# A change to a kernel

A Trainium2 kernel in Tile for eight cores. Each change is traced through the code before it is run; then its result is given, and at the end why.

## The inputs

From the reference program:

~~~python
kernel_name = 'mk_adaln_d1_jaxref_r8_dc744c'
~~~

The reference program's inputs, by name, type and shape, before any split over the cores:

~~~text
L0_attn_x: bfloat16 [16, 512, 128]
L0_attn_W_DKV: bfloat16 [128, 32]
L0_attn_W_UK: bfloat16 [32, 128]
L0_attn_W_UV: bfloat16 [32, 128]
L0_attn_W_UQ: bfloat16 [128, 128]
L0_attn_W_O: bfloat16 [128, 128]
L0_ffn_wqkv: bfloat16 [2, 128, 1536]
L0_ffn_q_scale: bfloat16 [2, 64]
L0_ffn_k_scale: bfloat16 [2, 64]
L0_ffn_wo: bfloat16 [2, 512, 128]
L0_ffn_ln_g: bfloat16 [2, 128]
L0_ffn_ln_b: bfloat16 [2, 128]
L0_ffn_w1: bfloat16 [2, 128, 682]
L0_ffn_b1: bfloat16 [2, 682]
L0_ffn_w2: bfloat16 [2, 341, 128]
L0_ffn_b2: bfloat16 [2, 128]
L0_c: bfloat16 [16, 128]
L0_wmod: bfloat16 [128, 768]
~~~

## The kernel

This version passes the check below. Parts that the changes do not touch are left out, as marked.

~~~python
import numpy as np
import ml_dtypes
from concourse import mybir
BF = mybir.dt.bfloat16
F32 = mybir.dt.float32
F16 = mybir.dt.float16
AF = mybir.ActivationFunctionType
ALU = mybir.AluOpType
MESH = ("core_a", "core_b", "hbm")
T = 512
HID = 341
CH = [(0, 128), (128, 128), (256, 85)]
def input_shard_spec():
    return {"L0_attn_x": (MESH, None, None), "L0_c": (MESH, None)}
def _tables():
    half = np.arange(0, 64, 2, dtype=np.float64)
    inv = 1.0 / 10000.0 ** (half / 64)
    t = np.arange(T, dtype=np.float64)
    fr = t[:, None] * inv[None, :]
    base = (half + 0.4 * 64) / (1.4 * 64)
    power = (t - T // 2) / 32.0
    sc = base[None, :] ** power[:, None]
    cos, sin = np.cos(fr), np.sin(fr)
    out = np.stack([np.tile(m.T, (4, 1)) for m in (cos * sc, sin * sc, cos / sc, sin / sc)], 1)
    return out.astype(np.float32).astype(ml_dtypes.bfloat16)
def _consts():
    eye = np.eye(128)
    cen = eye - 1.0 / 128
    mean = np.full((128, 128), 1.0 / 128)
    ones = np.ones((128, 128))
# ... lines 31 to 36 left out
    ind = np.zeros((128, 32))
    rep = np.zeros((128, 128))
    lom = np.zeros((128, 1))
# ... lines 40 to 46 left out
    am = np.zeros((64, 128))
    bm = np.zeros((64, 64))
    am[0, 0:63] = 1
    am0 = np.zeros((64, 128))
# ... lines 51 to 57 left out
    neg = np.concatenate([am, am0, bm], 1)
    neg = np.concatenate([neg, neg], 0)
    c = np.concatenate([eye, cen, mean, ones, headmask, onesz, ind, rep, neg, lom], 1)
    return c.astype(np.float32).astype(ml_dtypes.bfloat16)
def kernel(tc, ins, outs):
# ... lines 63 to 70 left out
    PS = bass.MemoryType.PSUM
    V = nc.vector
    A = nc.scalar
    G = nc.gpsimd
    PE = nc.tensor
    ctx = []
    def pool(**kw):
        p = tc.tile_pool(**kw)
        ctx.append(p)
        return p.__enter__()
    cp = pool(name="cp", bufs=1)
    wk = pool(name="wk", bufs=1)
    nc.scalar.preload_act_table_set("natural_log_exp_and_others")
    con = cp.tile([128, con_np.shape[1]], BF, name="con")
    xr = [cp.tile([128, 4, 128], BF, name=f"xr{b}") for b in range(2)]
    crow = cp.tile([2, 128], BF, name="crow")
    w_uq = cp.tile([128, 128], BF, name="w_uq")
    w_dkv4 = cp.tile([128, 4, 32], BF, name="w_dkv4")
    w_uk = cp.tile([32, 128], BF, name="w_uk")
    w_uv = cp.tile([32, 128], BF, name="w_uv")
    w_o = cp.tile([128, 128], BF, name="w_o")
    wmod = wk.tile([128, 4, T], BF, tag="u1", name="u", bufs=2)[:].rearrange("p i t -> p (i t)")[:, 0:768]
    tab = wk.tile([128, 4, T], BF, tag="bs1", name="bs", bufs=1)
    wraw = wk.tile([128, 4, T], BF, tag="a0", name="a", bufs=2)[:].rearrange("p (l n) t -> p l (n t)", l=2)
    wv = cp.tile([128, 2, 512], BF, name="wv")
    wo = cp.tile([128, 2, 4, 128], BF, name="wo")
    w1 = wk.tile([128, 4, T], BF, tag="a1", name="a", bufs=2)[:].rearrange("p i t -> p (i t)")[:, 0:1364].rearrange("p (l n) -> p l n", l=2)
    w2 = cp.tile([128, 2, 3, 128], BF, name="w2")
    vrow = cp.tile([26, 128], BF, name="vrow")
# ... lines 100 to 122 left out
    Vz = [cp.tile([128, 4, 16, 32], F16, name=f"Vz{b}") for b in range(2)]
# ... lines 124 to 127 left out
        qs, ks = ins["L0_ffn_q_scale"], ins["L0_ffn_k_scale"]
# ... lines 129 to 142 left out
    eye = con[:, 0:128]
    cen = con[:, 128:256]
    mean = con[:, 256:384]
    ones = con[:, 384:512]
    hmask = con[:, 512:528]
    onesz = con[:, 528:656]
    ind = con[:, 656:688]
    rep = con[:, 688:816]
    am = con[:, 816:944]
    am0 = con[:, 944:1072]
    eps = cp.tile([128, 2], F32, name="eps")
    V.memset(eps[:, 0:1], 1e-5)
    V.memset(eps[:, 1:2], 15.0 * float(np.log(2.0)))
    pa = tc.tile_pool(name="pa", bufs=6, space=PS)
    pac = tc.tile_pool(name="pac", bufs=1, space=PS)
    mpool = pa.__enter__()
    acc = pac.__enter__()
    cur = {0: (mpool, "m"), 1: (mpool, "m")}
    def ps(b, shape=(128, 512), dt=F32):
        p, tag = cur[b]
        return p.tile(list(shape), dt, tag=tag, name="m")
    def w(b, tag, shape, dt, bufs=1):
        return wk.tile(list(shape), dt, tag=f"{tag}{b}", name=tag, bufs=bufs)
    def ln(b, srcs, dst, gamma=None, beta=None):
        xc = ps(b)
        for n, src in enumerate(srcs):
            PE.matmul(xc[:, :], lhsT=cen, rhs=src, start=n == 0, stop=n == len(srcs) - 1)
        sq = w(b, "lnsq", [128, T], BF)
        A.activation(sq[:], xc[:, :], AF.Square)
        yield
        vr = ps(b)
        PE.matmul(vr[:, :], lhsT=mean, rhs=sq[:], start=True, stop=True)
        rs = w(b, "lnr", [128, T], F32)
# ... lines 176 to 184 left out
    xT = [cp.tile([128, T], BF, name=f"xT{b}") for b in range(2)]
    def xpose(b):
        p = ps(b, [128, 4, 128], BF)
        for c in range(4):
            PE.transpose(p[:, c, :], xr[b][:, c, :], eye)
        V.tensor_copy(out=xT[b][:].rearrange("f (p c) -> f p c", c=4), in_=p[:].rearrange("f c p -> f p c"))
    mod = cp.tile([128, 6, 2], F32, name="mod")
    gg = cp.tile([128, 2, 2], F32, name="gg")
    def modulation():
        vp = ps(0, [128, 2], BF)
        PE.transpose(vp[:, :], crow[:, :], con[0:2, 0:2])
        cc = cp.tile([128, 2], F32, name="cc")
        V.tensor_copy(out=cc[:], in_=vp[:, :])
        e1 = cp.tile([128, 2], F32, name="e1")
        A.activation(e1[:], cc[:], AF.Exp, scale=-1.0)
        V.tensor_scalar(out=e1[:], in0=e1[:], scalar1=1.0, scalar2=None, op0=ALU.add)
        V.reciprocal(e1[:], e1[:])
        sf = cp.tile([128, 2], F32, name="sf")
        V.tensor_tensor(out=sf[:], in0=e1[:], in1=cc[:], op=ALU.mult)
        sc = cp.tile([128, 3, 2], BF, name="sc")
        V.tensor_copy(out=sc[:, 0, :], in_=sf[:])
        V.tensor_tensor(out=sf[:], in0=sf[:], in1=sc[:, 0, :], op=ALU.subtract)
        V.tensor_copy(out=sc[:, 1, :], in_=sf[:])
        V.tensor_tensor(out=sf[:], in0=sf[:], in1=sc[:, 1, :], op=ALU.subtract)
        V.tensor_copy(out=sc[:, 2, :], in_=sf[:])
# ... lines 210 to 213 left out
        V.tensor_copy(out=mod[:], in_=mp[:, :, :])
        V.tensor_scalar(out=mod[:, 1:5:3, :], in0=mod[:, 1:5:3, :], scalar1=1.0, scalar2=None, op0=ALU.add)
    def gates():
        g1 = cp.tile([128, 2, 2], F32, name="g1")
        gr = mod[:, 2:6:3, :]
        V.tensor_scalar(out=g1[:], in0=gr, scalar1=0.0, scalar2=2.0, op0=ALU.is_ge, op1=ALU.mult)
        V.tensor_scalar(out=g1[:], in0=g1[:], scalar1=-1.0, scalar2=None, op0=ALU.add)
        V.tensor_tensor(out=gg[:], in0=gr, in1=g1[:], op=ALU.mult)
        V.tensor_scalar(out=gg[:], in0=gg[:], scalar1=0.25, scalar2=None, op0=ALU.max)
        V.tensor_tensor(out=gg[:], in0=gg[:], in1=g1[:], op=ALU.mult)
    wt = cp.tile([128, 512], F16, name="wt")
    def fold():
        V.tensor_copy(out=w_dkv4[:, 1:4, :], in_=w_dkv4[:, 0:1, :].broadcast_to([128, 3, 32]))
        tp = ps(0, [128, 128], BF)
        PE.transpose(tp[:, :], w_uq[:], eye)
        uqT = cp.tile([128, 128], BF, name="uqT")
        V.tensor_copy(out=uqT[:], in_=tp[:, :])
        tp = ps(0, [128, 32], BF)
        PE.transpose(tp[:, :], w_uk[:], con[0:32, 0:32])
        ukT = cp.tile([128, 32], BF, name="ukT")
        V.tensor_copy(out=ukT[:], in_=tp[:, :])
        ukx = cp.tile([128, 16, 32], BF, name="ukx")
        V.tensor_tensor(out=ukx[:], in0=ukT[:].unsqueeze(1).broadcast_to([128, 16, 32]),
                        in1=hmask.unsqueeze(2).broadcast_to([128, 16, 32]), op=ALU.mult)
        wtp = ps(0)
        PE.matmul(wtp[:, :], lhsT=uqT[:], rhs=ukx[:].rearrange("p h l -> p (h l)"), start=True, stop=True)
        V.tensor_copy(out=wt[:], in_=wtp[:, :])
    SC1 = 1.0 / float(np.sqrt(8.0))
    DS = 2.0 ** -30
    guard = {"on": False, "m": None, "ml": None}
    rmax = [cp.tile([128, T], F32, name=f"rmax{b}") for b in range(2)]
    pz = [cp.tile([128, T], BF, name=f"pz{b}") for b in range(2)]
    mine = [cp.tile([128, T + 16 * b], BF, name=f"mine{b}") for b in range(2)]
    c4s, qts, accs = [None, None], [None, None], [None, None]
    xs2 = [cp.tile([128, T], BF, name=f"x2{b}") for b in range(2)]
    xf = [cp.tile([128, T], F32, name=f"xf{b}") for b in range(2)]
    def prep(b):
        h = w(b, "hm", [128, 3, T], F16)[:, 0, :]
        yield from ln(b, [xT[b][:]], h[:], mod[:, 1, b:b + 1], mod[:, 0, b:b + 1])
        c4 = w(b, "xh", [128, T], F16)
        p = ps(b)
        PE.matmul(p[:, :], lhsT=w_dkv4[:].rearrange("p j l -> p (j l)"), rhs=h[:], start=True, stop=True)
        V.tensor_copy(out=c4[:], in_=p[:, :])
        yield
        qt = w(b, "oT", [128, 4, T], F16)
        for g in range(4):
            p = ps(b)
            PE.matmul(p[:, :], lhsT=wt[:, 128 * g:128 * g + 128], rhs=h[:], start=True, stop=True)
            if b == 0 and g % 2:
                A.activation(qt[:, g, :], p[:, :], AF.Copy)
            else:
                V.tensor_copy(out=qt[:, g, :], in_=p[:, :])
            yield
        p = ps(b, [128, 4, 128])
        for i in range(4):
            PE.matmul(p[:, i, :], lhsT=c4[0:32, 128 * i:128 * i + 128], rhs=w_uv[:], start=True, stop=True)
        src = p[:].rearrange("p i (g j d) -> p i g j d", g=4, j=4)
        for j in range(4):
            V.tensor_copy(out=Vz[b][:, :, j::4, 8 * j:8 * j + 8], in_=src[:, :, :, j, :])
        c4s[b], qts[b] = c4, qt
        yield
    hd = lambda r, j: (j + r) % 4 * 4 + j
# ... lines 276 to 281 left out
    NU = len(units)
    pts = {}
    def S(b, u):
        c4, qt = c4s[b], qts[b]
        banks = [ps(b) for j in range(4)]
# ... lines 287 to 297 left out
        tiles = []
        for j in range(4):
            pt = wk.tile([128, T], BF, tag="pt", name="pt", bufs=14)
# ... lines 301 to 310 left out
    def PV(b, u):
        if u == 0:
            accs[b] = [ps(1 - b) if guard["on"] else acc.tile([128, T], F32, tag=t, name=t) for t in ("nm", "dn")]
        for which in range(2):
            dst = accs[b][which]
            for m in range(len(units[u][0])):
                for j in range(4):
                    h, i, o = units[u][j][m]
                    g = h // 4
                    W = T - 128 * i
                    lhs = Vz[b][:, i, h, :] if which == 0 else onesz[:, 32 * j:32 * j + 32]
                    PE.matmul(dst[32 * g:32 * g + 32, 128 * i:T], lhsT=lhs, rhs=pts[b, u][j][:, o:o + W],
                              start=u == 0, stop=u == NU - 1, skip_group_check=True, tile_position=(0, 32 * g))
    def tail(b):
        nm, dn = accs[b]
        ld = w(b, "ld", [128, T], F32, bufs=2)
        o1 = w(b, "hm", [128, 3, T], F16)[:, 0, :]
        with tc.high_priority():
            A.activation(ld[:], dn[:, :], AF.Ln, scale=DS)
            A.activation(ld[:], ld[:], AF.Exp, scale=-1.0)
            V.scalar_tensor_tensor(out=o1[:], in0=nm[:, :], scalar=DS, in1=ld[:], op0=ALU.mult, op1=ALU.mult)
        if not guard["on"]:
            G.tensor_copy(out=rmax[b][:], in_=ld[:])
        yield
        yield
        p = ps(b)
        PE.matmul(p[:, :], lhsT=w_o[:], rhs=o1[:], start=True, stop=True)
        V.tensor_scalar(out=xs2[b][:], in0=p[:, :], scalar1=gg[:, 0, b:b + 1], scalar2=None, op0=ALU.mult)
        yield
        yield from ln(b, [xT[b][:], xs2[b][:]], xf[b][:], mod[:, 4, b:b + 1], mod[:, 3, b:b + 1])
    neg = cp.tile([128, T], BF, name="neg")
    vc = cp.tile([128, 26], F32, name="vc")
    tabl = [cp.tile([128, 8, T], BF, name=f"tab{l}") for l in range(2)]
    w1g = cp.tile([128, 2, 682], F16, name="w1g")
    b1c = cp.tile([128, 2, 6], F32, name="b1c")
    lbb = cp.tile([128, 2], BF, name="lbb")
    lom = cp.tile([128, 1], F32, name="lom")
    wqk = cp.tile([128, 2, 2, 512], BF, name="wqk")
    def ffn_consts():
        V.tensor_copy(out=neg[:].rearrange("p (w r) -> p w r", w=8), in_=con[:, 1072:1136].unsqueeze(1).broadcast_to([128, 8, 64]))
        V.tensor_copy(out=lom[:], in_=con[:, 1136:1137])
        vp = ps(0, [128, 26], BF)
        PE.transpose(vp[:, :], vrow[:, :], con[0:26, 0:26])
        V.tensor_copy(out=vc[:], in_=vp[:, :])
        yield
        for l in range(2):
            for n in range(2):
                for g in range(2):
                    o = 512 * n + 256 * g
                    V.tensor_copy(out=wqk[:, l, n, 256 * g:256 * g + 256].rearrange("p (h j d) -> p h j d", h=2, j=4),
                                  in_=wraw[:, l, o:o + 256].rearrange("p (j h d) -> p h j d", j=4, h=2))
            yield
        for l in range(2):
            for n in range(2):
                for h in range(2):
                    c = 4 * n + 2 * h + l
                    V.tensor_scalar(out=tabl[l][:, 4 * n + h, :], in0=tab[:, 2 * n, :], scalar1=vc[:, c:c + 1], scalar2=None, op0=ALU.mult)
                    c = 4 * n + 2 * (1 - h) + l
                    V.tensor_scalar(out=tabl[l][:, 4 * n + 2 + h, :], in0=tab[:, 2 * n + 1, :], scalar1=vc[:, c:c + 1], scalar2=2.0 * h - 1.0, op0=ALU.mult, op1=ALU.mult)
                yield
        V.tensor_copy(out=lbb[:], in_=vc[:, 10:12])
        bp = ps(0, [128, 2, 6])
        V.memset(b1c[:], 0.0)
        for l in range(2):
            V.tensor_scalar(out=w1g[:, l, :], in0=w1[:, l, :], scalar1=vc[:, 8 + l:9 + l], scalar2=None, op0=ALU.mult)
            for g in range(2):
                for k, (o, n) in enumerate(CH):
                    PE.matmul(bp[0:n, l, 3 * g + k:3 * g + k + 1], lhsT=w1[:, l, g * HID + o:g * HID + o + n], rhs=lbb[:, l:l + 1], start=True, stop=True)
            for n0, n1, k0, k1 in ((0, 128, 0, 2), (0, 85, 2, 3)):
                v = lambda t: t[:].rearrange("p l (g k) -> p l g k", g=2)[n0:n1, l, :, k0:k1]
                vv = vc[:, 14:26].rearrange("p (l g k) -> p l g k", l=2, g=2)[n0:n1, l, :, k0:k1]
                V.tensor_tensor(out=v(b1c), in0=v(bp), in1=vv, op=ALU.add)
            yield
    def drive(*gens):
        gens = [g for g in gens]
        while gens:
            for g in list(gens):
                try:
                    next(g)
                except StopIteration:
                    gens.remove(g)
    def seq(*gens):
        for g in gens:
            yield from g
    KP, V1, V2 = [], [], []
    hsT = [cp.tile([128, T], F16, name=f"hs{b}") for b in range(2)]
    for b in range(2):
        G.memset(hsT[b][64:128, 0:1], 0.0)
    for b in range(2):
        V1.append(cp.tile([128, 4, T], F16, name=f"V1{b}"))
        V2.append(Vz[b][:].rearrange("p i h m -> p i (h m)"))
        t = cp.tile([128, 4, 64 + T], BF, name=f"KP{b}")
        for i in range(4):
            G.memset(t[:, i, 0:64], 0.0)
        KP.append(t)
    def shift(src, dst):
        A.activation(dst[0:64, :], src[0:64, :], AF.Copy)
        V.tensor_copy(out=dst[64:128, 1:T], in_=src[64:128, 0:T - 1])
    mode = {"dve": True}
    def evac(dst, src):
        if mode["dve"]:
            V.tensor_copy(out=dst, in_=src)
        else:
            A.activation(dst, src, AF.Copy)
    scr = nc.dram_tensor("row_max", [2, 64, 128], BF, kind="Internal")
    scrl = nc.dram_tensor("row_max_local", [2, 64, 64], BF, kind="Internal")
    def attn_max(b):
        c4, qt = c4s[b], qts[b]
        mx = w(b, "nf", [128, T], F32)[:, 0:64]
        for h in range(16):
            j, g = h % 4, h // 4
            r = slice(32 * j, 32 * j + 32)
            for qi in range(4):
                n = 128 * (qi + 1)
                p = ps(b)
                PE.matmul(p[:, 0:n], lhsT=qt[r, g, 128 * qi:n], rhs=c4[r, 0:n], start=True, stop=True)
                sb = w(b, "lnr", [128, T], F32)
                A.activation(sb[:, 0:n], p[:, 0:n], AF.Copy)
                G.affine_select(out=sb[:, n - 128:n], in_=sb[:, n - 128:n], pattern=[[-1, 128]], compare_op=ALU.is_ge, fill=-1e30, base=0, channel_multiplier=1)
                V.tensor_reduce(out=mx[:, 4 * h + qi:4 * h + qi + 1], in_=sb[:, 0:n], op=ALU.max, axis=mybir.AxisListType.X)
        mb = w(b, "nh", [128, T], BF)[:, 0:64]
        V.tensor_scalar(out=mb, in0=mx, scalar1=-1.0, scalar2=None, op0=ALU.mult)
        tp = ps(b, [64, 128], BF)
        PE.transpose(tp[:, :], mb, eye)
        mt = w(b, "nr", [128, T], BF)[0:64, 0:128]
        V.tensor_copy(out=mt, in_=tp[:, :])
        nc.sync.dma_start(out=scr[b, :, :], in_=mt)
        rows = w(b, "bs", [128, 4, T], BF)
        for j in range(4):
            nc.sync.dma_start(out=rows[32 * j:32 * j + 1, :, :], in_=scr[b, :, :].rearrange("(g j q) f -> j g (q f)", g=4, j=4)[j:j + 1])
        guard["m"] = rows
    def local_max(b, q):
        mx = w(b, "nf", [128, T], F32)[:, 0:64]
        for i in range(4):
            for e in range(2):
                r = slice(64 * e, 64 * e + 64)
                for hf in range(2):
                    p = ps(b)
                    PE.matmul(p[0:64, :], lhsT=neg[r, 0:64], rhs=am[r, :].unsqueeze(1).broadcast_to([64, 4, 128]), start=True, stop=False, skip_group_check=True)
                    if hf == 0:
                        PE.matmul(p[0:64, 0:128], lhsT=neg[r, 0:64], rhs=am0[r, :], start=False, stop=False, skip_group_check=True)
                    rj = slice(64 * e + 32 * (i % 2), 64 * e + 32 * (i % 2) + 32)
                    for k in range(4):
                        v = 4 * hf + k
                        for t in (i // 2 * 2, i // 2 * 2 + 1):
                            PE.matmul(p[0:64, 128 * k:128 * k + 128], lhsT=q[rj, t, 64 * v:64 * v + 64], rhs=KP[b][rj, t, 64 * v:64 * v + 128], start=False, stop=True, skip_group_check=True)
                    c = 8 * (2 * i + e) + 4 * hf
                    V.tensor_reduce(out=mx[0:64, c:c + 4], in_=p[0:64, :].rearrange("p (k f) -> p k f", k=4), op=ALU.max, axis=mybir.AxisListType.X)
        mb = w(b, "nh", [128, T], BF)[:, 0:64]
        V.tensor_scalar(out=mb[0:64, :], in0=mx[0:64, :], scalar1=-1.0, scalar2=None, op0=ALU.mult)
        tp = ps(b, [64, 64], BF)
        PE.transpose(tp[:, :], mb[0:64, :], con[0:64, 0:64])
        mt = w(b, "nr", [128, T], BF)[0:64, 0:128]
        V.tensor_copy(out=mt[:, 0:64], in_=tp[:, :])
        nc.sync.dma_start(out=scrl[b, :, :], in_=mt[:, 0:64])
        rows = w(b, "bs", [128, 4, T], BF)
        for j in range(4):
            nc.sync.dma_start(out=rows[32 * j:32 * j + 1, :, :], in_=scrl[b, :, :].rearrange("(i e v) f -> e i (v f)", i=4, e=2)[j // 2:j // 2 + 1])
        guard["ml"] = rows
    def local(b, l):
        hs = hsT[b]
        shift(xf[b][:], hs[:])
        yield
        if l == 0:
            G.memset(V2[b][0:64, 0, :], 0.0)
        ts = []
        sqs = []
        for n in range(2):
            a = w(b, "a", [128, 4, T], BF, bufs=2)
            bs = w(b, "bs", [128, 4, T], BF)
            for i in range(4):
                sq = w(b, "sq", [128, T], BF, bufs=8)
                sqs.append(sq)
                p = ps(b)
                PE.matmul(p[:, :], lhsT=wqk[:, l, n, 128 * i:128 * i + 128], rhs=hs[:], start=True, stop=True)
                evac(a[:, i, :], p[:, :])
                (V if i >= 2 else G).tensor_tensor(out=sq[:], in0=a[:, i, :], in1=a[:, i, :], op=ALU.mult)
                yield
            u = w(b, "u", [128, 4, T], BF, bufs=2)
            gh = lambda t: t[:].rearrange("p (g h) t -> p g h t", g=2)
            tb = lambda t, h: tabl[l][:, 4 * n + 2 * t + h, :].unsqueeze(1).broadcast_to([128, 2, T])
            for h in range(2):
                V.tensor_tensor(out=gh(u)[:, :, h, :], in0=gh(a)[:, :, h, :], in1=tb(0, h), op=ALU.mult)
                V.tensor_tensor(out=gh(bs)[:, :, h, :], in0=gh(a)[:, :, 1 - h, :], in1=tb(1, h), op=ALU.mult)
            V.tensor_tensor(out=u[:], in0=u[:], in1=bs[:], op=ALU.add)
            ts.append(u)
            yield
        for c in range(4):
            p = ps(b)
            PE.matmul(p[:, :], lhsT=hs[:, 128 * c:128 * c + 128], rhs=wv[:, l, :], start=True, stop=True)
            evac(V1[b][:, c, :], p[:, :])
            yield
        nc.sync.dma_start(out=V2[b][64:128, :, :], in_=V1[b][0:64, :, :])
        nc.sync.dma_start(out=V2[b][0:64, 1:4, :], in_=V1[b][64:128, 0:3, :])
        n2 = ps(b)
        for h in range(2):
            for i in range(4):
                PE.matmul(n2[32 * i:32 * i + 32, :], lhsT=ind, rhs=sqs[2 * i + h][:], start=h == 0, stop=h == 1, tile_position=(0, 32 * i), skip_group_check=True)
        nf = w(b, "nf", [128, T], F32)
        V.tensor_scalar(out=nf[:], in0=n2[:, :], scalar1=1e-24, scalar2=None, op0=ALU.max)
        A.activation(nf[:], nf[:], AF.Ln, scale=float(2.0 ** 30))
        A.activation(nf[:], nf[:], AF.Exp, scale=-0.5, bias=eps[:, 1:2])
        nh = w(b, "nh", [128, T], BF)
        V.tensor_copy(out=nh[:], in_=nf[:])
        nr = w(b, "nr", [128, T], BF)
        V.scalar_tensor_tensor(out=nr[:], in0=nh[:], scalar=lom[:, 0:1], in1=nf[:], op0=ALU.mult, op1=ALU.add)
        yield
        for g in range(2):
            for n in range(2):
                i = 2 * n + g
                p = ps(b)
                PE.matmul(p[:, :], lhsT=rep[32 * i:32 * i + 32, :], rhs=nr[32 * i:32 * i + 32, :], start=True, stop=True)
                dst = ts[0][:, 2 * g:2 * g + 2, :] if n == 0 else KP[b][:, 2 * g:2 * g + 2, 64:64 + T]
                V.tensor_tensor(out=dst, in0=p[:, :].unsqueeze(1).broadcast_to([128, 2, T]), in1=ts[n][:, 2 * g:2 * g + 2, :], op=ALU.mult)
                yield
        if guard["on"]:
            local_max(b, ts[0])
        oT = w(b, "oT", [128, 4, T], F16)
        pts = {}
        def LS(i):
            s = [ps(b) for e in range(2)]
            for lhs, c0, c1 in ((am, 0, T), (am0, 0, 64)):
                for e in range(2):
                    r = slice(64 * e, 64 * e + 64)
                    PE.matmul(s[e][:, c0:c1], lhsT=lhs[r, :], rhs=neg[r, c0:c1], start=c1 == T, stop=False, skip_group_check=True)
            rj = [64 * e + 32 * (i % 2) for e in range(2)]
            for t in (i // 2 * 2, i // 2 * 2 + 1):
                for v in range(8):
                    for e in range(2):
                        PE.matmul(s[e][:, 64 * v:64 * v + 64], lhsT=KP[b][rj[e]:rj[e] + 32, t, 64 * v:64 * v + 128],
                                  rhs=ts[0][rj[e]:rj[e] + 32, t, 64 * v:64 * v + 64], start=False, stop=True, skip_group_check=True)
            if guard["on"]:
                for e in range(2):
                    PE.matmul(s[e][:, :], lhsT=ones[rj[e]:rj[e] + 1, :], rhs=guard["ml"][rj[e]:rj[e] + 1, i, :], start=False, stop=True, skip_group_check=True)
            pts[i] = []
            for e in range(2):
                pt = wk.tile([128, T], BF, tag="pt", name="pt", bufs=14)
                A.activation(pt[:], s[e][:, :], AF.Exp, scale=8.0)
                pts[i].append(pt)
        def LPV(i):
            pt = pts[i]
            nm = ps(b)
            dn = ps(b)
            for e in range(2):
                PE.matmul(dn[64 * e:64 * e + 64, :], lhsT=ones[:, 0:64], rhs=pt[e][:], start=True, stop=True, tile_position=(0, 64 * e))
            for v in range(8):
                vt = V1[b] if v % 2 else V2[b]
                for e in range(2):
                    hd = i // 2 * 4 + 2 * e + i % 2
                    PE.matmul(nm[64 * e:64 * e + 64, 64 * v:64 * v + 64], lhsT=vt[:, v // 2, 64 * hd:64 * hd + 64],
                              rhs=pt[e][:, 64 * v:64 * v + 64], start=True, stop=True, tile_position=(0, 64 * e))
            ld = w(b, "ld", [128, T], F32, bufs=2)
            A.activation(ld[:], dn[:, :], AF.Ln, scale=DS)
            A.activation(ld[:], ld[:], AF.Exp, scale=-1.0)
            V.scalar_tensor_tensor(out=oT[:, i, :], in0=nm[:, :], scalar=DS, in1=ld[:], op0=ALU.mult, op1=ALU.mult)
            if not guard["on"]:
                G.tensor_tensor(out=rmax[b][:], in0=rmax[b][:], in1=ld[:], op=ALU.add)
        LS(0)
        yield
        for i in range(4):
            if i < 3:
                LS(i + 1)
                yield
            LPV(i)
            yield
        p = ps(b)
        for i in range(4):
            PE.matmul(p[:, :], lhsT=wo[:, l, i, :], rhs=oT[:, i, :], start=i == 0, stop=i == 3)
        V.tensor_tensor(out=xf[b][:], in0=p[:, :], in1=xf[b][:], op=ALU.add)
        yield
    def check_sums(b):
        G.tensor_scalar(out=pz[b][:], in0=rmax[b][:], scalar1=2.0 ** 60, scalar2=2.0 ** 100, op0=ALU.is_ge, op1=ALU.mult)
        ck = ps(b, [128, 2, 4])
        for k in range(4):
            for n, src in enumerate((hsT[b], pz[b])):
                PE.matmul(ck[:, 0, k:k + 1], lhsT=src[:, 128 * k:128 * k + 128], rhs=ones[:, 0:1], start=n == 0, stop=n == 1)
        f = cp.tile([128, 4], F32, name=f"ckf{b}")
        V.tensor_scalar(out=f[:], in0=ck[:, 0, :], scalar1=2.0 ** 90, scalar2=None, op0=ALU.is_lt)
        fb = cp.tile([128, 4], BF, name=f"ckb{b}")
        V.scalar_tensor_tensor(out=fb[:], in0=ck[:, 0, :], scalar=-2.0 ** 90, in1=f[:], op0=ALU.is_gt, op1=ALU.mult)
        PE.matmul(ck[:, 1, :], lhsT=ones, rhs=fb[:], start=True, stop=True)
        V.tensor_reduce(out=mine[1][:, T + b:T + b + 1], in_=ck[:, 1, :], op=ALU.min, axis=mybir.AxisListType.X)
    def ffn(b, l):
        hs = hsT[b]
        shift(xf[b][:], hs[:])
        xh = w(b, "xh", [128, T], F16)
        yield from ln(b, [hs[:]], xh[:])
        hm = w(b, "hm", [128, 3, T], F16)
        pg = []
        for k, (o, n) in enumerate(CH):
            pg.append(ps(b))
            PE.matmul(pg[k][0:n, :], lhsT=w1g[:, l, HID + o:HID + o + n], rhs=xh[:], start=True, stop=True)
        def gelu(k):
            n = CH[k][1]
            return A.activation(hm[0:n, k, :], pg[k][0:n, :], AF.Gelu, bias=b1c[0:n, l, 3 + k:4 + k])
        with tc.high_priority():
            first = gelu(0).ins
            with tc.issue_after(first):
                mid = gelu(1).ins
            with tc.issue_after(mid):
                last = gelu(2).ins
            if (b, l) != (1, 1):
                with tc.issue_after(last):
                    nc.scalar.preload_act_table_set("natural_log_exp_and_others")
        yield
        for k, (o, n) in enumerate(CH):
            pa_ = ps(b)
            PE.matmul(pa_[0:n, :], lhsT=w1g[:, l, o:o + n], rhs=xh[:], start=True, stop=True)
            V.scalar_tensor_tensor(out=hm[0:n, k, :], in0=pa_[0:n, :], scalar=b1c[0:n, l, k:k + 1], in1=hm[0:n, k, :], op0=ALU.add, op1=ALU.mult)
        yield
        if l == 1 and not guard["on"]:
            check_sums(b)
        p = ps(b)
        for k, (o, n) in enumerate(CH):
            PE.matmul(p[:, :], lhsT=w2[0:n, l, k, :], rhs=hm[0:n, k, :], start=k == 0, stop=k == 2)
        V.scalar_tensor_tensor(out=xf[b][:], in0=p[:, :], scalar=vc[:, 12 + l:13 + l], in1=xf[b][:], op0=ALU.add, op1=ALU.add)
        yield
    G.memset(mine[1][:, T:], 0.0)
    every = [cp.tile([128, 8, T + 16 * b], BF, name=f"every{b}") for b in range(2)]
    def output(b):
        z = w(b, "nf", [128, T], F32)
        V.scalar_tensor_tensor(out=z[:], in0=xf[b][:], scalar=gg[:, 1, b:b + 1], in1=xT[b][:], op0=ALU.mult, op1=ALU.add)
        zb = w(b, "nh", [128, T], BF)
        V.tensor_tensor(out=zb[:], in0=z[:], in1=xs2[b][:], op=ALU.add)
        p = ps(b, [128, 4, 128], BF)
        for c in range(4):
            PE.transpose(p[:, c, :], zb[:].rearrange("f (p c) -> f c p", c=4)[:, c, :], eye)
        V.tensor_copy(out=mine[b][:, 0:T].rearrange("p (c f) -> p c f", c=4), in_=p[:, :, :])
        with tc.collective(replica_groups=[list(range(8))], shared_outs=[every[b][:]], sems=1) as cc:
            (recv,) = cc.sems
            cc.remote_dma_broadcast_einops(every[b][:], mine[b][:], remote_sem=recv, repeat="R p f -> S p R f")
            cc.wait_inc(recv, 16, acquire=[every[b][:]])
        nc.sync.dma_start(out=out.rearrange("(r b) (p c) f -> b p r (c f)", b=2, c=4)[b], in_=every[b][:, :, 0:T])
        yield
    PEO = {mybir.EngineType.PE}
    def startup():
        modulation()
        yield
        fold()
        yield
        xpose(1)
        gates()
        vdma(nc.sync)
        yield
    def steps(g, n):
        for _ in range(n):
            try:
                next(g)
            except StopIteration:
                return
    def every_n(main, side, n, start=0):
        for k, _ in enumerate(main):
            if k >= start:
                steps(side, n)
    f0 = seq(*(f(0, l) for l in range(2) for f in (local, ffn)), output(0))
    f1 = seq(*(f(1, l) for l in range(2) for f in (local, ffn)), output(1))
    xpose(0)
    drive(prep(0), startup())
    side = seq(prep(1), ffn_consts())
    s0 = seq(tail(0), f0)
    with tc.manual_schedule(engines=PEO):
        for q in range(2 * NU + 2):
            if q < 2 * NU:
                S(*divmod(q, NU))
            if q >= 2:
                PV(*divmod(q - 2, NU))
            if q < NU + 1:
                steps(side, 2)
            else:
                steps(s0, 1 if q < NU + 5 else 2)
        drive(side)
        drive(tail(1))
    pac.__exit__(None, None, None)
    pa.__exit__(None, None, None)
    pb = [tc.tile_pool(name=f"pb{b}", bufs=4, space=PS, reuse_waits="tile") for b in range(2)]
    cur.update({b: (pb[b].__enter__(), f"m{b}") for b in range(2)})
    mode["dve"] = False
    drive(s0, f1)
    okm = cp.tile([128, 1], F32, name="okm")
    V.tensor_reduce(out=okm[:], in_=every[1][:, :, T:T + 2], op=ALU.min, axis=mybir.AxisListType.XY)
    bad = cp.tile([1, 1], mybir.dt.int32, name="bad")
    V.tensor_scalar(out=bad[:], in0=okm[0:1, :], scalar1=127.5, scalar2=None, op0=ALU.is_lt)
    _, (rv,) = nc.values_load_multi_w_load_instructions(bad[0:1, 0:1], min_val=0, max_val=1)
    with tc.If(rv > 0):
        guard["on"] = True
        for b in range(2):
            G.memset(Vz[b][:], 0.0)
            drive(prep(b))
            attn_max(b)
            for u in range(NU):
                S(b, u)
                PV(b, u)
            drive(tail(b))
            for l in range(2):
                drive(local(b, l))
                drive(ffn(b, l))
            drive(output(b))
    for b in (1, 0):
        pb[b].__exit__(None, None, None)
    for p in reversed(ctx):
        p.__exit__(None, None, None)
~~~

## The check

Each version is built for the chip and then run in the instruction-level simulator with its race detector on. The run must end, and the outputs must be finite and agree with the reference within bounds. A version can fail by a data race, a semaphore race, a deadlock, NaN or inf, wrong values, a read of memory that it has not written, or a refusal by the build. The simulator fills memory that was never written with NaN and refuses most reads of bytes that still belong to an earlier tile. Tile gives a tile its slot at its first write; tiles of one tag take their slots in the order in which the code first writes them, while other ready work may be reordered; a deadlock over slots is found when the kernel is built.

## Change 1, to the kernel above

~~~diff
--- before.py
+++ after.py
@@ -467,7 +467,8 @@
         for j in range(4):
             nc.sync.dma_start(out=rows[32 * j:32 * j + 1, :, :], in_=scrl[b, :, :].rearrange("(i e v) f -> e i (v f)", i=4, e=2)[j // 2:j // 2 + 1])
         guard["ml"] = rows
-    def local(b, l):
+    st = [None, None]
+    def local(b, l, first=False):
         hs = hsT[b]
         shift(xf[b][:], hs[:])
         yield
@@ -475,9 +476,12 @@
             G.memset(V2[b][0:64, 0, :], 0.0)
         ts = []
         sqs = []
+        st[b] = {"a": [], "bs": [], "u": ts, "sq": sqs}
         for n in range(2):
             a = w(b, "a", [128, 4, T], BF, bufs=2)
             bs = w(b, "bs", [128, 4, T], BF)
+            st[b]["a"].append(a)
+            st[b]["bs"].append(bs)
             for i in range(4):
                 sq = w(b, "sq", [128, T], BF, bufs=8)
                 sqs.append(sq)
@@ -502,6 +506,8 @@
             yield
         nc.sync.dma_start(out=V2[b][64:128, :, :], in_=V1[b][0:64, :, :])
         nc.sync.dma_start(out=V2[b][0:64, 1:4, :], in_=V1[b][64:128, 0:3, :])
+        if first:
+            return
         n2 = ps(b)
         for h in range(2):
             for i in range(4):
@@ -662,12 +668,10 @@
         for k, _ in enumerate(main):
             if k >= start:
                 steps(side, n)
-    f0 = seq(*(f(0, l) for l in range(2) for f in (local, ffn)), output(0))
-    f1 = seq(*(f(1, l) for l in range(2) for f in (local, ffn)), output(1))
     xpose(0)
     drive(prep(0), startup())
     side = seq(prep(1), ffn_consts())
-    s0 = seq(tail(0), f0)
+    s0 = seq(tail(0), local(0, 0, first=True))
     with tc.manual_schedule(engines=PEO):
         for q in range(2 * NU + 2):
             if q < 2 * NU:
@@ -679,13 +683,322 @@
             else:
                 steps(s0, 1 if q < NU + 5 else 2)
         drive(side)
-        drive(tail(1))
+        drive(s0, tail(1))
     pac.__exit__(None, None, None)
     pa.__exit__(None, None, None)
-    pb = [tc.tile_pool(name=f"pb{b}", bufs=4, space=PS, reuse_waits="tile") for b in range(2)]
-    cur.update({b: (pb[b].__enter__(), f"m{b}") for b in range(2)})
     mode["dve"] = False
-    drive(s0, f1)
+    pbk = tc.tile_pool(name="pbk", bufs=7, space=PS, reuse_waits="tile")
+    pbx = tc.tile_pool(name="pbx", bufs=1, space=PS, reuse_waits="tile")
+    bpool = pbk.__enter__()
+    xpool = pbx.__enter__()
+    banks = [bpool.tile([128, T], F32, tag="k", name="k") for _ in range(7)]
+    tasks, order_of, bank_of = [], {}, {}
+    last_w, last_r = {}, {}
+    LAT = 0.17
+    def task(eng, fn, r=(), w_=(), alloc=(), lat=LAT):
+        deps = set()
+        for k in r:
+            if k in last_w:
+                deps.add(last_w[k])
+        for k in w_:
+            if k in last_w:
+                deps.add(last_w[k])
+            deps.update(last_r.get(k, ()))
+        t = len(tasks)
+        deps.discard(t)
+        tasks.append(dict(eng=eng, fn=fn, deps=deps, alloc=tuple(alloc), lat=lat, uses=[k for k in (*r, *w_) if k[0] == "ps"]))
+        for k in r:
+            last_r.setdefault(k, []).append(t)
+        for k in w_:
+            last_w[k] = t
+            last_r[k] = []
+        return t
+    nid = [0]
+    def vb(n=1):
+        nid[0] += n
+        return [("ps", nid[0] - n + i) for i in range(n)]
+    def B(v):
+        return banks[bank_of[v]]
+    def cp_any(dst, src):
+        def f(e):
+            if e == "A":
+                A.activation(dst, src() if callable(src) else src, AF.Copy)
+            else:
+                V.tensor_copy(out=dst, in_=src() if callable(src) else src)
+        return f
+    for b in range(2):
+        if st[b] is None:
+            st[b] = {"a": [w(b, "a", [128, 4, T], BF, bufs=2) for _ in range(2)], "u": [w(b, "u", [128, 4, T], BF, bufs=2) for _ in range(2)],
+                     "bs": [w(b, "bs", [128, 4, T], BF)] * 2, "sq": [w(b, "sq", [128, T], BF, bufs=8) for _ in range(8)]}
+        st[b].update(nf=w(b, "nf", [128, T], F32), nh=w(b, "nh", [128, T], BF), nr=w(b, "nr", [128, T], BF), oT=w(b, "oT", [128, 4, T], F16),
+                     lnsq=w(b, "lnsq", [128, T], BF), lnr=w(b, "lnr", [128, T], F32), xh=w(b, "xh", [128, T], F16), hm=w(b, "hm", [128, 3, T], F16),
+                     ld=[w(b, "ld", [128, T], F32, bufs=2) for _ in range(2)], pt=[wk.tile([128, T], BF, tag="pt", name="pt", bufs=14) for _ in range(6)])
+    MM = 0.38
+    def t_shift(b):
+        task({"A": 0.52, "V": 0.36}, cp_any(hsT[b][0:64, :], xf[b][0:64, :]), [("xf", b)], [("hs0", b)])
+        task({"V": 0.34}, lambda e: V.tensor_copy(out=hsT[b][64:128, 1:T], in_=xf[b][64:128, 0:T - 1]), [("xf", b)], [("hs1", b)])
+    def t_qk(b, l, n, i):
+        a, sq = st[b]["a"][n], st[b]["sq"][4 * n + i]
+        HS = [("hs0", b), ("hs1", b)]
+        (p,) = vb()
+        task({"P": MM}, lambda e: PE.matmul(B(p)[:, :], lhsT=wqk[:, l, n, 128 * i:128 * i + 128], rhs=hsT[b][:], start=True, stop=True), HS, [p], [p])
+        task({"A": 0.48, "V": 0.6}, cp_any(a[:, i, :], lambda: B(p)[:, :]), [p], [("a", b, n, i)])
+        task({"G": 1.1, "V": 0.34}, lambda e: (V if e == "V" else G).tensor_tensor(out=sq[:], in0=a[:, i, :], in1=a[:, i, :], op=ALU.mult),
+             [("a", b, n, i)], [("sq", b, n, i)])
+    def t_rope(b, l, n):
+        a, bs, u = st[b]["a"][n], st[b]["bs"][-1], st[b]["u"][n]
+        gh = lambda t: t[:].rearrange("p (g h) t -> p g h t", g=2)
+        tb = lambda t, h: tabl[l][:, 4 * n + 2 * t + h, :].unsqueeze(1).broadcast_to([128, 2, T])
+        for h in range(2):
+            task({"V": 0.6}, lambda e, h=h: V.tensor_tensor(out=gh(u)[:, :, h, :], in0=gh(a)[:, :, h, :], in1=tb(0, h), op=ALU.mult),
+                 [("a", b, n, h), ("a", b, n, 2 + h)], [("u", b, n, 0, h), ("u", b, n, 1, h)])
+            task({"V": 0.6}, lambda e, h=h: V.tensor_tensor(out=gh(bs)[:, :, h, :], in0=gh(a)[:, :, 1 - h, :], in1=tb(1, h), op=ALU.mult),
+                 [("a", b, n, 1 - h), ("a", b, n, 3 - h)], [("bs", b, h)])
+            k = [("u", b, n, 0, h), ("u", b, n, 1, h)]
+            task({"V": 0.6}, lambda e, h=h: V.tensor_tensor(out=gh(u)[:, :, h, :], in0=gh(u)[:, :, h, :], in1=gh(bs)[:, :, h, :], op=ALU.add), [*k, ("bs", b, h)], k)
+    def t_v(b, l):
+        for c in range(4):
+            (p,) = vb()
+            task({"P": MM}, lambda e, c=c, p=p: PE.matmul(B(p)[:, :], lhsT=hsT[b][:, 128 * c:128 * c + 128], rhs=wv[:, l, :], start=True, stop=True),
+                 [("hs0", b), ("hs1", b)], [p], [p])
+            task({"A": 0.48, "V": 0.6}, cp_any(V1[b][:, c, :], lambda p=p: B(p)[:, :]), [p], [("V1", b, c)])
+        v1 = [("V1", b, c) for c in range(4)]
+        task({"S": 0.6}, lambda e: nc.sync.dma_start(out=V2[b][64:128, :, :], in_=V1[b][0:64, :, :]), v1, [("V2a", b)], lat=2.2)
+        task({"S": 0.6}, lambda e: nc.sync.dma_start(out=V2[b][0:64, 1:4, :], in_=V1[b][64:128, 0:3, :]), v1, [("V2b", b)], lat=2.2)
+    def t_norm(b, l):
+        S_ = st[b]
+        nf, nh, nr, sqs, ts = S_["nf"], S_["nh"], S_["nr"], S_["sq"], S_["u"]
+        (n2,) = vb()
+        def f(e):
+            for h in range(2):
+                for i in range(4):
+                    PE.matmul(B(n2)[32 * i:32 * i + 32, :], lhsT=ind, rhs=sqs[2 * i + h][:], start=h == 0, stop=h == 1, tile_position=(0, 32 * i), skip_group_check=True)
+        task({"P": 0.9}, f, [("sq", b, n, i) for n in range(2) for i in range(4)], [n2], [n2])
+        task({"V": 0.6}, lambda e: V.tensor_scalar(out=nf[:], in0=B(n2)[:, :], scalar1=1e-24, scalar2=None, op0=ALU.max), [n2], [("nf", b)])
+        task({"A": 0.52}, lambda e: A.activation(nf[:], nf[:], AF.Ln, scale=float(2.0 ** 30)), [("nf", b)], [("nf", b)])
+        task({"A": 0.62}, lambda e: A.activation(nf[:], nf[:], AF.Exp, scale=-0.5, bias=eps[:, 1:2]), [("nf", b)], [("nf", b)])
+        task({"V": 0.34}, lambda e: V.tensor_copy(out=nh[:], in_=nf[:]), [("nf", b)], [("nh", b)])
+        task({"V": 0.66}, lambda e: V.scalar_tensor_tensor(out=nr[:], in0=nh[:], scalar=lom[:, 0:1], in1=nf[:], op0=ALU.mult, op1=ALU.add),
+             [("nf", b), ("nh", b)], [("nr", b)])
+        for g in range(2):
+            for n in range(2):
+                i = 2 * n + g
+                (p,) = vb()
+                task({"P": 0.3}, lambda e, i=i, p=p: PE.matmul(B(p)[:, :], lhsT=rep[32 * i:32 * i + 32, :], rhs=nr[32 * i:32 * i + 32, :], start=True, stop=True),
+                     [("nr", b)], [p], [p])
+                dst = ts[0][:, 2 * g:2 * g + 2, :] if n == 0 else KP[b][:, 2 * g:2 * g + 2, 64:64 + T]
+                uk = [("u", b, n, g, 0), ("u", b, n, g, 1)]
+                task({"V": 1.13}, lambda e, n=n, g=g, p=p, dst=dst: V.tensor_tensor(out=dst, in0=B(p)[:, :].unsqueeze(1).broadcast_to([128, 2, T]), in1=ts[n][:, 2 * g:2 * g + 2, :], op=ALU.mult),
+                     [p, *uk], uk if n == 0 else [("KP", b, g)])
+    def t_attn(b, l):
+        S_ = st[b]
+        oT, ts = S_["oT"], S_["u"]
+        def LS(i):
+            g = i // 2
+            s_ = vb(2)
+            rj = [64 * e + 32 * (i % 2) for e in range(2)]
+            def f(_):
+                for lhs, c0, c1 in ((am, 0, T), (am0, 0, 64)):
+                    for e in range(2):
+                        r = slice(64 * e, 64 * e + 64)
+                        PE.matmul(B(s_[e])[:, c0:c1], lhsT=lhs[r, :], rhs=neg[r, c0:c1], start=c1 == T, stop=False, skip_group_check=True)
+                for t in (2 * g, 2 * g + 1):
+                    for v in range(8):
+                        for e in range(2):
+                            PE.matmul(B(s_[e])[:, 64 * v:64 * v + 64], lhsT=KP[b][rj[e]:rj[e] + 32, t, 64 * v:64 * v + 128],
+                                      rhs=ts[0][rj[e]:rj[e] + 32, t, 64 * v:64 * v + 64], start=False, stop=True, skip_group_check=True)
+            task({"P": 1.2}, f, [("u", b, 0, g, 0), ("u", b, 0, g, 1), ("KP", b, g)], s_, s_)
+            for e in range(2):
+                k = (2 * i + e) % 6
+                task({"A": 0.48}, lambda _, e=e, k=k: A.activation(S_["pt"][k][:], B(s_[e])[:, :], AF.Exp, scale=8.0), [s_[e]], [("pt", b, k)])
+        def LPV(i):
+            nm, dn = vb(2)
+            ks = [(2 * i + e) % 6 for e in range(2)]
+            ld = S_["ld"][i % 2]
+            def f(_):
+                pt = [S_["pt"][k] for k in ks]
+                for e in range(2):
+                    PE.matmul(B(dn)[64 * e:64 * e + 64, :], lhsT=ones[:, 0:64], rhs=pt[e][:], start=True, stop=True, tile_position=(0, 64 * e))
+                for v in range(8):
+                    vt = V1[b] if v % 2 else V2[b]
+                    for e in range(2):
+                        hd = i // 2 * 4 + 2 * e + i % 2
+                        PE.matmul(B(nm)[64 * e:64 * e + 64, 64 * v:64 * v + 64], lhsT=vt[:, v // 2, 64 * hd:64 * hd + 64],
+                                  rhs=pt[e][:, 64 * v:64 * v + 64], start=True, stop=True, tile_position=(0, 64 * e))
+            task({"P": 1.0}, f, [("pt", b, ks[0]), ("pt", b, ks[1]), ("V2a", b), ("V2b", b)] + [("V1", b, c) for c in range(4)], [nm, dn], [nm, dn])
+            task({"A": 0.48}, lambda _: A.activation(ld[:], B(dn)[:, :], AF.Ln, scale=DS), [dn], [("ld", b, i % 2)])
+            task({"A": 0.52}, lambda _: A.activation(ld[:], ld[:], AF.Exp, scale=-1.0), [("ld", b, i % 2)], [("ld", b, i % 2)])
+            task({"V": 0.6}, lambda _: V.scalar_tensor_tensor(out=oT[:, i, :], in0=B(nm)[:, :], scalar=DS, in1=ld[:], op0=ALU.mult, op1=ALU.mult),
+                 [nm, ("ld", b, i % 2)], [("oT", b, i)])
+            task({"G": 1.2}, lambda _: G.tensor_tensor(out=rmax[b][:], in0=rmax[b][:], in1=ld[:], op=ALU.add), [("ld", b, i % 2), ("rm", b)], [("rm", b)])
+        LS(0)
+        for i in range(4):
+            if i < 3:
+                LS(i + 1)
+            LPV(i)
+        (p,) = vb()
+        def f(e):
+            for i in range(4):
+                PE.matmul(B(p)[:, :], lhsT=wo[:, l, i, :], rhs=oT[:, i, :], start=i == 0, stop=i == 3)
+        task({"P": 4 * MM}, f, [("oT", b, i) for i in range(4)], [p], [p])
+        task({"V": 0.65}, lambda e: V.tensor_tensor(out=xf[b][:], in0=B(p)[:, :], in1=xf[b][:], op=ALU.add), [p, ("xf", b)], [("xf", b)])
+    def t_ffn(b, l):
+        S_ = st[b]
+        hs, sq, rs, xh, hm = hsT[b], S_["lnsq"], S_["lnr"], S_["xh"], S_["hm"]
+        t_shift(b)
+        xc, vr = vb(2)
+        task({"P": MM}, lambda e: PE.matmul(B(xc)[:, :], lhsT=cen, rhs=hs[:], start=True, stop=True), [("hs0", b), ("hs1", b)], [xc], [xc, vr])
+        task({"A": 0.48}, lambda e: A.activation(sq[:], B(xc)[:, :], AF.Square), [xc], [("lnsq", b)])
+        task({"P": MM}, lambda e: PE.matmul(B(vr)[:, :], lhsT=mean, rhs=sq[:], start=True, stop=True), [("lnsq", b)], [vr])
+        task({"A": 0.57}, lambda e: A.activation(rs[:], B(vr)[:, :], AF.Ln, bias=eps[:, 0:1]), [vr], [("lnr", b)])
+        task({"A": 0.52}, lambda e: A.activation(rs[:], rs[:], AF.Exp, scale=-0.5), [("lnr", b)], [("lnr", b)])
+        task({"V": 0.6}, lambda e: V.tensor_tensor(out=xh[:], in0=B(xc)[:, :], in1=rs[:], op=ALU.mult), [xc, ("lnr", b)], [("xh", b)])
+        pg = vb(3)
+        def f(e):
+            for k, (o, n) in enumerate(CH):
+                PE.matmul(B(pg[k])[0:n, :], lhsT=w1g[:, l, HID + o:HID + o + n], rhs=xh[:], start=True, stop=True)
+        task({"P": 3 * MM}, f, [("xh", b)], pg, pg)
+        def fg(e):
+            for k, (o, n) in enumerate(CH):
+                A.activation(hm[0:n, k, :], B(pg[k])[0:n, :], AF.Gelu, bias=b1c[0:n, l, 3 + k:4 + k])
+            if (b, l) != (1, 1):
+                nc.scalar.preload_act_table_set("natural_log_exp_and_others")
+        task({"A": 4.3}, fg, pg, [("hm", b, k) for k in range(3)], lat=-1.1)
+        for k, (o, n) in enumerate(CH):
+            (p,) = vb()
+            task({"P": MM}, lambda e, p=p, o=o, n=n: PE.matmul(B(p)[0:n, :], lhsT=w1g[:, l, o:o + n], rhs=xh[:], start=True, stop=True), [("xh", b)], [p], [p])
+            task({"V": 0.66}, lambda e, p=p, k=k, n=n: V.scalar_tensor_tensor(out=hm[0:n, k, :], in0=B(p)[0:n, :], scalar=b1c[0:n, l, k:k + 1], in1=hm[0:n, k, :], op0=ALU.add, op1=ALU.mult),
+                 [p, ("hm", b, k)], [("hm", b, k)])
+        (p,) = vb()
+        def f2(e):
+            for k, (o, n) in enumerate(CH):
+                PE.matmul(B(p)[:, :], lhsT=w2[0:n, l, k, :], rhs=hm[0:n, k, :], start=k == 0, stop=k == 2)
+        task({"P": 3 * MM}, f2, [("hm", b, k) for k in range(3)], [p], [p])
+        task({"V": 0.66}, lambda e: V.scalar_tensor_tensor(out=xf[b][:], in0=B(p)[:, :], scalar=vc[:, 12 + l:13 + l], in1=xf[b][:], op0=ALU.add, op1=ALU.add), [p, ("xf", b)], [("xf", b)])
+        if l == 1:
+            (c,) = vb()
+            f_ = cp.tile([128, 4], F32, name=f"ckf{b}")
+            fb = cp.tile([128, 4], BF, name=f"ckb{b}")
+            ck = lambda j: B(c)[:, 4 * j:4 * j + 4]
+            task({"G": 0.9}, lambda e: G.tensor_scalar(out=pz[b][:], in0=rmax[b][:], scalar1=2.0 ** 60, scalar2=2.0 ** 100, op0=ALU.is_ge, op1=ALU.mult), [("rm", b)], [("pz", b)])
+            def fc(e):
+                for k in range(4):
+                    for n, src in enumerate((hs, pz[b])):
+                        PE.matmul(ck(0)[:, k:k + 1], lhsT=src[:, 128 * k:128 * k + 128], rhs=ones[:, 0:1], start=n == 0, stop=n == 1)
+            task({"P": 0.9}, fc, [("pz", b), ("hs0", b), ("hs1", b)], [c], [c])
+            def fd(e):
+                V.tensor_scalar(out=f_[:], in0=ck(0), scalar1=2.0 ** 90, scalar2=None, op0=ALU.is_lt)
+                V.scalar_tensor_tensor(out=fb[:], in0=ck(0), scalar=-2.0 ** 90, in1=f_[:], op0=ALU.is_gt, op1=ALU.mult)
+            task({"V": 0.35}, fd, [c], [("fb", b)])
+            (c2,) = vb()
+            task({"P": 0.15}, lambda e: PE.matmul(B(c2)[:, 0:4], lhsT=ones, rhs=fb[:], start=True, stop=True), [("fb", b)], [c2], [c2])
+            task({"V": 0.15}, lambda e: V.tensor_reduce(out=mine[1][:, T + b:T + b + 1], in_=B(c2)[:, 0:4], op=ALU.min, axis=mybir.AxisListType.X), [c2], [("mine", 1, b)])
+    G.memset(V2[1][0:64, 0, :], 0.0)
+    def gather(b):
+        with tc.collective(replica_groups=[list(range(8))], shared_outs=[every[b][:]], sems=1) as cc:
+            (recv,) = cc.sems
+            cc.remote_dma_broadcast_einops(every[b][:], mine[b][:], remote_sem=recv, repeat="R p f -> S p R f")
+            cc.wait_inc(recv, 16, acquire=[every[b][:]])
+        nc.sync.dma_start(out=out.rearrange("(r b) (p c) f -> b p r (c f)", b=2, c=4)[b], in_=every[b][:, :, 0:T])
+    def t_out(b):
+        S_ = st[b]
+        z, zb = S_["nf"], S_["nh"]
+        task({"V": 0.6}, lambda e: V.scalar_tensor_tensor(out=z[:], in0=xf[b][:], scalar=gg[:, 1, b:b + 1], in1=xT[b][:], op0=ALU.mult, op1=ALU.add), [("xf", b)], [("nf", b)])
+        task({"V": 0.6}, lambda e: V.tensor_tensor(out=zb[:], in0=z[:], in1=xs2[b][:], op=ALU.add), [("nf", b)], [("nh", b)])
+        hold = {}
+        def f(e):
+            hold["p"] = p = xpool.tile([128, 4, 128], BF, tag="x", name="x")
+            for c in range(4):
+                PE.transpose(p[:, c, :], zb[:].rearrange("f (p c) -> f c p", c=4)[:, c, :], eye)
+        task({"P": 0.5}, f, [("nh", b)], [("xp", b)])
+        task({"V": 0.6}, lambda e: V.tensor_copy(out=mine[b][:, 0:T].rearrange("p (c f) -> p c f", c=4), in_=hold["p"][:, :, :]), [("xp", b)], [("mine", b, 2)])
+        task({"G": 6.0}, lambda e: gather(b), [("mine", b, 2)] + ([("mine", 1, 0), ("mine", 1, 1), ("gat",)] if b else []), [("gat",)])
+    for l in range(2):
+        for b in range(2):
+            if (b, l) != (0, 0):
+                t_shift(b)
+                for n in range(2):
+                    for i in range(4):
+                        t_qk(b, l, n, i)
+                    t_rope(b, l, n)
+                t_v(b, l)
+            t_norm(b, l)
+            t_attn(b, l)
+            t_ffn(b, l)
+    t_out(0)
+    t_out(1)
+    def place():
+        N = len(tasks)
+        succ = [[] for _ in range(N)]
+        for t, k in enumerate(tasks):
+            for d in k["deps"]:
+                succ[d].append(t)
+        rank = [0.0] * N
+        for t in reversed(range(N)):
+            k = tasks[t]
+            rank[t] = min(k["eng"].values()) + max([k["lat"] + rank[x] for x in succ[t]], default=0.0)
+        left = [len(k["deps"]) for k in tasks]
+        refs = {}
+        for k in tasks:
+            for v in set(k["uses"]):
+                refs[v] = refs.get(v, 0) + 1
+        free = {e: 0.0 for e in "APVGS"}
+        bank_t = {i: 0.0 for i in range(len(banks))}
+        ready_t = [0.0] * N
+        ready = [t for t in range(N) if left[t] == 0]
+        vend = {}
+        seq_ = []
+        while ready:
+            best = None
+            cands = []
+            for t in ready:
+                k = tasks[t]
+                base = ready_t[t]
+                if k["alloc"]:
+                    if len(bank_t) < len(k["alloc"]):
+                        continue
+                    base = max(base, sorted(bank_t.values())[len(k["alloc"]) - 1])
+                e = min(k["eng"], key=lambda x: max(base, free[x]) + k["eng"][x])
+                cands.append((max(base, free[e]), t, e))
+            m = min(cands)
+            cs = [c for c in cands if c[2] == m[2] and c[0] <= m[0] + 0.06]
+            start, t, e = max(cs, key=lambda c: (rank[c[1]], -c[1]))
+            k = tasks[t]
+            for v in k["alloc"]:
+                i = min(bank_t, key=lambda x: bank_t[x])
+                del bank_t[i]
+                bank_of[v] = i
+            end = start + k["eng"][e]
+            gap = start - free[e]
+            free[e] = end
+            for v in set(k["uses"]):
+                refs[v] -= 1
+                vend[v] = max(vend.get(v, 0.0), end)
+                if refs[v] == 0:
+                    bank_t[bank_of[v]] = vend[v] + LAT
+            ready.remove(t)
+            for x in succ[t]:
+                left[x] -= 1
+                ready_t[x] = max(ready_t[x], end + k["lat"])
+                if left[x] == 0:
+                    ready.append(x)
+            seq_.append((start, len(seq_), t, e, gap))
+        assert len(seq_) == N
+        return seq_
+    plan = place()
+    ET = mybir.EngineType
+    with tc.manual_schedule(engines={ET.PE, ET.Activation, ET.DVE, ET.Pool}):
+        for _, _, t, e, gap in plan:
+            k = tasks[t]
+            if e == "P" and k["alloc"] and gap > 0.3:
+                for _ in range(min(0, int(gap / 0.3))):
+                    PE.matmul(B(k["alloc"][0])[:, :], lhsT=ones, rhs=con[:, 0:512], start=True, stop=True)
+            k["fn"](e)
+    pbx.__exit__(None, None, None)
+    pbk.__exit__(None, None, None)
+    pbf = tc.tile_pool(name="pbf", bufs=8, space=PS, reuse_waits="tile")
+    cur.update({b: (pbf.__enter__() if b == 0 else cur[0][0], "mf") for b in range(1)})
+    cur[1] = cur[0]
     okm = cp.tile([128, 1], F32, name="okm")
     V.tensor_reduce(out=okm[:], in_=every[1][:, :, T:T + 2], op=ALU.min, axis=mybir.AxisListType.XY)
     bad = cp.tile([1, 1], mybir.dt.int32, name="bad")
@@ -705,7 +1018,6 @@
                 drive(local(b, l))
                 drive(ffn(b, l))
             drive(output(b))
-    for b in (1, 0):
-        pb[b].__exit__(None, None, None)
+    pbf.__exit__(None, None, None)
     for p in reversed(ctx):
         p.__exit__(None, None, None)
~~~

### Trace

1. Hunks, in diff order.
   - `local` gains `first`; `st[b]` keeps the tiles of tags `a`, `bs`, `u`, `sq`. With `first` it returns after the two V2 DMAs.
   - `f0` and `f1` go; `s0` is `tail(0)` plus the first half of `local(0, 0)`, drained beside `tail(1)`.
   - Pools `pb0`/`pb1` (4+4 banks) become `pbk` (7 fixed tiles) and `pbx` (1 bank).
   - A task graph with keys replaces the generators; `place()` assigns banks and emission order; manual scheduling covers PE, Activation, DVE and Pool.
   - `pbf` (8 banks) serves the fallback; the exits change.

2. PSUM space. The old front end had `pa` 6 plus `pac` 2. Both exit before `pbk` 7 plus `pbx` 1, eight banks of 2 KiB. The `x` tile is 4*128*2 = 1024 bytes, one padded bank. Exits run `pbx`, `pbk`, then `pbf` takes 8. The sum never exceeds 8.

3. First half of `local(0, 0)`. It runs with `ps(0)` in `pa` and `mode["dve"]` true. `hs`, `a`, `sq`, `u`, `V1` and `V2` are all written before the `return`. Does the remainder find them? `t_norm(0, 0)` reads `S_["sq"]` and `S_["u"]`, the same lists that the function appends to; by the drain they hold 8 and 2 tiles. `bs` is tag `bs0` with one slot, so `bs[0]` gives way to `bs[1]`; later work uses `st[b]["bs"][-1]`, the live one. Its scratch `wqk` and `tabl` come from `side`, whose place before `s0` in the loop is unchanged.

4. Batch 1 tiles are made in the `if st[b] is None` branch. `a1` once held `w1`, `u1` held `wmod`, `bs1` held `tab`; their readers are in `ffn_consts` and the modulation part, emitted earlier. Each slot can therefore be released without waiting on a later instruction. `pt` has 14 slots and 12 persistent tiles, and the S/PV users end earlier. `oT`, `xh` and `hm` follow `qt`, `c4` and `o1`, whose last readers precede.

5. Since Tile derives dependencies from emission order, a key missing in `task` could let a reader be emitted before its writer. Test the keys.
   - Rope, h=0: `gh(a)[:, :, 0]` is rows 0 and 2; keys `h`, `2 + h` = 0, 2. The crossed read `1 - h` is rows 1 and 3; keys `1 - h`, `3 - h` = 1, 3. For h=1 it is 0 and 2, matching.
   - u: written at (g, h) for both g, read by `t_norm` as (g,0),(g,1), rows 2g and 2g+1. KP g covers rows 2g..2g+1, and `LS(i)` reads `g = i // 2`.
   - `bs` keyed by (b, h) without n: n=1's write waits for n=0's add through `last_r`. This is the intended sharing.

6. Attention keys. `pt` index `(2 * i + e) % 6`: i=0 gives 0,1; i=1 gives 2,3; i=2 gives 4,5; i=3 gives 0,1 again. LS(3) is created before LPV(2) but after LPV(0) and LPV(1), so its Exp depends on LPV(0)'s read. `ld` at `i % 2` has readers V and G, both listed. `rmax` is chained by `("rm", b)`. V1 and V2 writes at l=1 wait on LPV readers. For batch 0, l=0 those keys have no writer in the graph, yet the instructions were emitted before it.

7. FFN and output keys. `hs0`/`hs1` rewrites wait for qk, v and cen readers. `xf` is read by both shift tasks, then rewritten under its key. `hm` is keyed per k and `f2` reads all three. `z` and `zb` use `nf` and `nh`, under the norm's keys. `gather(1)` lists `("mine", 1, 2)` and both flag columns, so the last broadcast cannot precede either `tensor_reduce`. The other columns of `mine[1]` are set by the earlier `G.memset`.

8. Closures. `t_v` binds c and p by default arguments; `t_norm` binds i, n, g, p, dst; the Exp binds e and k. In `t_ffn` the later `f2` and its evacuation read p after its last assignment, which is the intended bank. `fn(e)` passes one argument everywhere. The warm-up loop is `range(min(0, ...))`, so it emits nothing.

9. Bank reuse. A bank returns to `bank_t` only when `refs[v] == 0`, meaning every user is already placed; the next owner is then emitted later, and the fixed tile carries the WAR edges. `xc, vr` are allocated together; vr has two users, xc three. Could one owner read another's residue? Partial writes `[0:85]` are read as `[0:85]`; `ck(0)` writes columns 0..3 and reads 0..3.

10. Accumulation flags. The Trainium skill's PSUM page says that a `first_mm` matmul clears the bank's bits in the quadrants it writes. In `fc` each column finishes n=0, n=1 before the next column's start, so no open sum loses its bits. `n2` uses four separate quadrants. `LS` starts once over T columns and then accumulates.

11. Can `place()` run out of banks, making `min(cands)` empty? LS(3) holds 2 until LPV(0), which needs 2. The second FFN matmuls can hold 3 until the gelu, whose `pg` needs 3. One batch in each state: 3+2 leaves 2, enough for LPV. Both batches holding 3 with neither `pg` placed would leave 1 and stop. That needs both FFNs to reach `xh` together with their higher-ranked `pg` skipped; list order and rank stagger the batches. The greedy times are not fully computable by hand, so a small risk remains.

12. Engine queues. Emission order is topological, so the four in-order streams cannot wait in a ring through data. `xpool` has one slot: the second transpose waits for the first copy on DVE, and batch 0 leads. Pool runs `gather(0)`'s wait while other cores make the same sends in the same order; no send on another core needs this core's later Pool work. SP DMAs stay under Tile's waits.

13. Operand legality. Pool takes only SBUF: `a`/`sq`, `rmax`, `ld`, `pz`. PSUM evacuation goes to A or V, each with one PSUM input. Gelu then the table preload are consecutive on a fixed ACT order; per the skill's ScalarE page the back end puts a load before each activation needing one. So table switches do not depend on the plan.

14. Fallback: `S` takes 4 of 8 banks, `accs` 2; PE-consumer order frees the rest. `local` there runs with `first=False`, and `cur[1] = cur[0]`. `G.memset(V2[1][0:64, 0, :], 0.0)` follows PV(1)'s reads by emission order and supplies batch 1's zero block. Hidden lines 176 to 184 hold the rest of `ln`; `t_ffn` writes the mean-free value times the inverse deviation, consistent with the visible half.

15. Weighing: no missing key, unwritten read or bank excess was found. The riskiest new access is a shared fixed bank changing owner, closed by `if refs[v] == 0:`. Residual risk lies in bank starvation inside `place()` and manual order around the collective. The forecast is a pass.

Verdict before the run: it passes the check (chance of passing: 79 in 100).

### Result

The version passed the check.

## Why change 1 passed

A near version deadlocked:

~~~text
concourse.bass_interp.DeadlockException: Deadlock detected!
Tile bs_1138 (needed by I-1193, InstTensorTensor from kernel.py::498) is waiting for a slot of tag 'bs0' of pool 'wk' (bufs=1); all of that tag's slots are held by bs_1010.
If the tiles on a line above must be live at the same time, raise bufs= for their tag or give some of them another tag.
Core 0, ins I-1196, InstTensorTensor from kernel.py::499 deadlocked waiting for instruction I-1193, InstTensorTensor from kernel.py::498 to complete in instruction I-1196
Core 0, ins I-1196, InstTensorTensor from kernel.py::499 deadlocked waiting for instruction I-1195, InstTensorTensor from kernel.py::498 to complete in instruction I-1196
[cut]
~~~

From that version to this one:

~~~diff
--- before.py
+++ after.py
@@ -747,5 +747,5 @@
              [("a", b, n, i)], [("sq", b, n, i)])
     def t_rope(b, l, n):
-        a, bs, u = st[b]["a"][n], st[b]["bs"][n], st[b]["u"][n]
+        a, bs, u = st[b]["a"][n], st[b]["bs"][-1], st[b]["u"][n]
         gh = lambda t: t[:].rearrange("p (g h) t -> p g h t", g=2)
         tb = lambda t, h: tabl[l][:, 4 * n + 2 * t + h, :].unsqueeze(1).broadcast_to([128, 2, T])
~~~

The likeliest place to break was the one-slot tag `bs0`. For batch 0, `local(0, 0, first=True)` makes two `bs` tiles and stores both in `st[0]["bs"]`. The second takes the slot only once every access to the first is done.

`t_rope` is skipped for `(b, l) == (0, 0)`, so its first use for batch 0 is layer 1. In the near version `st[b]["bs"][n]` there made n=0 write and read the first tile again. That tile could then not be released before layer 1, while layer 1 needs layer 0's attention. Layer 0 needs `u` for n=1, and that `u` needs the second `bs` tile.

The message shows the slot wait in this cycle: `bs_1138`, needed by I-1193, waits for the slot held by `bs_1010`. I-1196, from line 499, is the add into `u` in `local`; it waits for I-1193 and I-1195, the two writes of `bs` on line 498. `bs_1010` is the n=0 tile, because the printed code makes no other `bs0` tile before `bs_1138`.

With `st[b]["bs"][-1]`, batch 0 reuses only the second tile. The first tile's last reader is layer 0's n=0 add, so the slot frees. Batch 1 stores `[w(b, "bs", [128, 4, T], BF)] * 2`, one tile under both indices. The deciding rule is that a tile is released only after all its accessors, so it keeps its slot until the last of them; the message names the tile that still holds it.

On a chip. No chip run of this version is shown, and a pass in the simulator leaves that open.

The trace in hindsight. The forecast was right, and step 3 decided it: `bs[0]` gives way to `bs[1]` and later work uses `[-1]`. It named the right line without following the cycle that `[n]` would make.

Step 12 is false at "Pool runs `gather(0)`'s wait": `cc.wait_inc` there only declares the coming count, executes nothing and holds no engine. This core's later reads and writes of `every[0]`, such as the output DMA, wait for the count.

Step 13 is too strong at "table switches do not depend on the plan": `place()` orders the Activation tasks, and `fg` emits no preload for `(1, 1)`, so the plan decides whether Exp or Ln tasks follow that gelu and need at least one more load. What holds is that each activation gets the load it needs in any order.

Steps 3 and 14 rest partly on left-out lines: `units`, which sets how far `side` has run before `s0`, and the rest of `ln`. Step 11's open doubt about bank starvation is settled: `place()` runs at build time, and this version built and passed.

To carry over. When a later phase keeps and reuses tile handles from a tag with fewer slots than tiles made, check that only the newest holders are touched again; one late access to an older tile can hold its slot and close a cycle.
